# A change to a kernel

A Trainium2 kernel in raw Bass. Each change is traced through the code before it is run; then its result is given, and at the end why.

## The inputs

From the reference program:

~~~python
kernel_name = 'mk_perceiver_d2_seqx_r2_c9a521'
~~~

The reference program's inputs, by name, type and shape:

~~~text
x: float32 [8, 64, 512]
ctx_1024: float32 [8, 512, 512]
mask_BxS2_ik0: int32 [8, 512]
L0_xattn_ln_gamma: float32 [512]
L0_xattn_ln_beta: float32 [512]
L0_xattn_w_q: float32 [512, 1024]
L0_xattn_w_kv: float32 [512, 2048]
L0_xattn_w_out: float32 [1024, 512]
L0_xattn_b_out: float32 [512]
L0_xattn_gate: float32 [1]
L0_attn_Wq: float32 [512, 512]
L0_attn_Wk: float32 [512, 512]
L0_attn_Wv: float32 [512, 512]
L0_attn_Wo: float32 [512, 512]
L0_attn_W_gamma: float32 [16]
L0_attn_b_gamma: float32 [16]
L0_attn_W_lambda: float32 [16]
L0_attn_b_lambda: float32 [16]
L0_ffn_positions: int32 [512]
L0_ffn_theta: float32 [32]
L0_ffn_gamma1: float32 [512]
L0_ffn_gamma2: float32 [512]
L0_ffn_q_w: float32 [512, 1024]
L0_ffn_q_b: float32 [1024]
L0_ffn_k_w: float32 [512, 1024]
L0_ffn_k_b: float32 [1024]
L0_ffn_v_w: float32 [512, 1024]
L0_ffn_v_b: float32 [1024]
L0_ffn_o_w: float32 [1024, 512]
L0_ffn_o_b: float32 [512]
L0_ffn_router_w: float32 [512, 31]
L0_ffn_router_b: float32 [31]
L0_ffn_sh_w1: float32 [512, 512]
L0_ffn_sh_b1: float32 [512]
L0_ffn_sh_w2: float32 [512, 512]
L0_ffn_sh_b2: float32 [512]
L0_ffn_re_w1: float32 [31, 512, 512]
L0_ffn_re_b1: float32 [31, 512]
L0_ffn_re_w2: float32 [31, 512, 512]
L0_ffn_re_b2: float32 [31, 512]
L1_xattn_Wq: float32 [512, 512]
L1_xattn_bq: float32 [512]
L1_xattn_Wk: float32 [512, 512]
L1_xattn_bk: float32 [512]
L1_xattn_Wv: float32 [512, 512]
L1_xattn_bv: float32 [512]
L1_xattn_Wo: float32 [512, 512]
L1_xattn_bo: float32 [512]
L1_attn_Wq: float32 [512, 512]
L1_attn_Wk: float32 [512, 512]
L1_attn_Wv: float32 [512, 512]
L1_attn_Wo: float32 [512, 512]
L1_attn_Wig: float32 [512, 4]
L1_attn_big: float32 [4]
L1_attn_Wfg: float32 [512, 4]
L1_attn_bfg: float32 [4]
L1_attn_norm_w: float32 [4, 128]
L1_attn_Wdown: float32 [512, 512]
L1_ffn_gate_w: float32 [512, 16]
L1_ffn_gate_b: float32 [16]
L1_ffn_w1: float32 [16, 512, 704]
L1_ffn_b1: float32 [16, 704]
L1_ffn_w3: float32 [16, 512, 704]
L1_ffn_b3: float32 [16, 704]
L1_ffn_w2: float32 [16, 704, 512]
L1_ffn_b2: float32 [16, 512]
L1_ffn_sw1: float32 [512, 1408]
L1_ffn_sb1: float32 [1408]
L1_ffn_sw3: float32 [512, 1408]
L1_ffn_sb3: float32 [1408]
L1_ffn_sw2: float32 [1408, 512]
L1_ffn_sb2: float32 [512]
~~~

## The kernel

This version passes the check below. Parts that the changes do not touch are left out, as marked.

~~~python
from contextlib import ExitStack
import concourse.bass as bass
from concourse import mybir
import numpy as np
P = 128
F32 = mybir.dt.float32
F32R = mybir.dt.float32r
I32 = mybir.dt.int32
U32 = mybir.dt.uint32
ALU = mybir.AluOpType
ACT = mybir.ActivationFunctionType
AX_X = mybir.AxisListType.X
NSEQ, SEQ, DIM, CTX = 8, 64, 512, 512
TOK = NSEQ * SEQ
NT = TOK // P
KT = DIM // P
HEADS = 16
# ... lines 18 to 23 left out
CAP = TOK
# ... lines 25 to 39 left out
for _name, _w in [("b_out", 512), ("gate", 1), ("W_gamma", 16), ("b_gamma", 16), ("W_lambda", 16),
                  ("b_lambda", 16), ("gamma1", 512), ("gamma2", 512), ("o_b", 512), ("sh_b2", 512),
                  ("router_b", E0), ("bo", 512), ("norm_w", 512), ("b_ifg", 8), ("sb2", 512), ("gate_b", E1)]:
# ... lines 43 to 47 left out
        self.queue, self.emit, self.after = queue, emit, after
        self.awaited, self.count = False, None
class Queue:
    def __init__(self, sem):
        self.sem, self.steps = sem, []
    def __call__(self, emit, *after):
# ... lines 54 to 56 left out
        self.steps.append(step)
        return step
    def number(self):
        n = 0
        for s in self.steps:
# ... lines 62 to 72 left out
    def _run(self, eng, at, seen):
        while at < len(self.steps):
            s = self.steps[at]
            if isinstance(s, EndIf):
                return at
            self._wait(eng, s.after, seen)
            if isinstance(s, BeginIf):
# ... lines 80 to 87 left out
            if isinstance(s, Transfer):
# ... lines 89 to 93 left out
    def _skip(self, eng, begin, end, seen):
        before, skipped = self.steps[begin].reached, self.steps[end].reached - self.steps[begin].reached
# ... lines 96 to 100 left out
        for s in self.steps[begin:end]:
            if isinstance(s, Transfer) and s.stand_in is None and not s.local:
                streams.setdefault(id(s.stream), []).append(s)
            elif isinstance(s, Transfer) and s.stand_in and self.steps[begin].inner:
# ... lines 105 to 110 left out
class BeginIf(Step):
    inner = False
class EndIf(Step):
# ... lines 114 to 117 left out
class Transfer(Step):
# ... lines 119 to 124 left out
def transfer(issuer, stream, emit, *after):
    t = Transfer(issuer, stream, emit, [s for s in after if s is not None])
    for s in t.after:
        s.awaited = True
    issuer.steps.append(t)
    return t
class Ring:
    def __init__(self, buffers):
        self.buffers, self.read, self.n = buffers, [None] * len(buffers), 0
        self.closed = ()
    def take(self, i=None):
        if i is None:
            while self.n % len(self.buffers) in self.closed:
                self.n += 1
            i = self.n % len(self.buffers)
            self.n += 1
        return i, self.buffers[i], self.read[i]
    def free(self, i, step):
        self.read[i] = step
def build_program(nc, A, out_dram):
    ctx = ExitStack()
    def sbuf(name, shape, dt=F32):
        return ctx.enter_context(nc.sbuf_tensor(name, shape, dt))
    x = sbuf("x_tok", [P, NT, DIM])
    xn = sbuf("xn_tok", [P, NT, DIM])
# ... lines 150 to 168 left out
    banks = [ctx.enter_context(nc.psum_tensor(f"bank{i}", [P, 512], F32)) for i in range(8)]
    def sem(name):
        return ctx.enter_context(nc.semaphore(name))
# ... lines 172 to 176 left out
    def row(name, j=0, n=None):
        a, w = ROWS[name]
        return rows[:, a + j:a + j + (w if n is None else n)]
# ... lines 180 to 198 left out
    def stage_end():
        last = [next(s for s in reversed(q.steps) if not isinstance(s, (BeginIf, EndIf))) for q in compute]
        fence.clear()
        fence.extend(last)
        for q in compute:
            q(lambda e: e.nop(), *last)
    fence = []
    class only_if:
        def __init__(self, flag, *after, inner=False):
            self.flag, self.after, self.inner = flag, after, inner
        def __enter__(self):
            for q in compute + (sp,):
                for a in self.after:
                    a.awaited = True
                q.steps.append(BeginIf(q, self.flag, list(self.after)))
                q.steps[-1].inner = self.inner
        def __exit__(self, *exc):
            for q in compute + (sp,):
                q.steps.append(EndIf(q, None, []))
# ... lines 218 to 232 left out
    wring = Ring(wslots)
# ... lines 234 to 292 left out
    rows_stream, load_rows = Stream(sem("s_rows")), []
    cleared_streams = {layer: Stream(sem(f"s_cleared{layer}")) for layer in (0, 1)}
    def load_late():
        load_rows.append(transfer(sp, rows_stream,
# ... lines 297 to 302 left out
    def inverse_root(dst, src, eps, *after):
        a = dve(lambda e: e.tensor_scalar(dst, src, eps, None, ALU.add), *after)
        a = act(lambda e: e.activation(dst, dst, ACT.Sqrt), a)
        return dve(lambda e: e.reciprocal(dst, dst), a)
    def layer_norm(i, src, dst, slot, *after):
        return layer_scale(i, src, dst, slot, layer_statistics(i, src, slot, *after))
    def layer_statistics(i, src, slot, *after):
        st = norm_small[:, slot, i, :]
        a = dve(lambda e: e.bn_stats(st[:, 0:6], src[:, i, :]), *after)
        a = dve(lambda e: e.bn_aggr(st[:, 6:8], st[:, 0:6]), a)
        a = dve(lambda e: e.tensor_scalar(st[:, 8:9], st[:, 7:8], EPS_LN, None, ALU.add), a)
        return act(lambda e: e.activation(st[:, 8:9], st[:, 8:9], ACT.Sqrt), a)
    def layer_scale(i, src, dst, slot, a):
        st = norm_small[:, slot, i, :]
        r = dve(lambda e: e.reciprocal(st[:, 8:9], st[:, 8:9]), a)
        return dve(lambda e: e.tensor_scalar(dst[:, i, :], src[:, i, :], st[:, 6:7], st[:, 8:9],
                                             ALU.subtract, ALU.mult), r)
    def rms_norm(i, src, dst, gamma, *after):
# ... lines 321 to 325 left out
        r = inverse_root(st[:, 1:2], st[:, 0:1], EPS_LN, a)
        return dve(lambda e: e.scalar_tensor_tensor(out=dst[:, i, :], in0=src[:, i, :], scalar=st[:, 1:2],
                                                    in1=gamma, op0=ALU.mult, op1=ALU.mult), r, load_rows[0])
    squared = [None]
    class FeatureMajor:
        def __init__(self, src, dst, ring, affine=False):
            self.src, self.dst, self.ring, self.affine = src, dst, ring, affine
            self.banks = [ring.take() for _ in range(KT)]
        def tile(self, i, written):
            for k, (_, bank, free) in enumerate(self.banks):
# ... lines 336 to 338 left out
        def finish(self):
            dst, done = self.dst, []
            for k, (bi, bank, _) in enumerate(self.banks):
# ... lines 342 to 350 left out
                done.append(c)
            return done
    def to_feature_major(src, dst, ring, written, affine=False):
        f = FeatureMajor(src, dst, ring, affine)
        for i in range(NT):
            f.tile(i, written[i])
        return f.finish()
    def multiply(srcT, nk, weights, ring, finish, *after):
        out = []
        for i in range(NT):
# ... lines 361 to 366 left out
            out.append(f)
# ... lines 368 to 370 left out
    def multiply_and_normalise(srcT, nk, weights, finish, norm, src, *after):
        written, normed = [], []
        f = FeatureMajor(src, xnT, Ring(banks[4:8]))
        for i, step in multiply(srcT, nk, weights, Ring(banks[0:3]), finish, *after):
            written.append(step)
            normed.append(norm(i, step))
            if i > 0:
                f.tile(i - 1, normed[i - 1])
        f.tile(NT - 1, normed[NT - 1])
        return written, normed, f.finish()
    ctx_stream = Stream(sem("s_ctx"))
    mask_streams = [Stream(sem("s_mask0")), Stream(sem("s_mask1"))]
    def cross_attention(layer, head_dim, scale, load_weights, q_affine, masked, meanwhile=None):
        parts = HEADS * head_dim // DIM
        tiles = HEADS * head_dim // P
        steps, pairs = parts * NSEQ, HEADS // 2 // parts
        L = Layout(SPLIT_ARENA)
# ... lines 388 to 390 left out
        if layer == 1:
            assert L.at <= EXPERTS_END
            L = Layout(EXPERTS_END)
# ... lines 394 to 396 left out
        prob = [xn[:, i, :] for i in range(2)]
        probT = [xn[:, i, :].rearrange("p (a b) -> p a b", a=CTX // P) for i in range(2, 4)]
        keep = [L(CTX) for _ in range(2)] if masked else None
        banks_p, banks_s = Ring(banks[0:3]), Ring(banks[3:5])
        banks_t, banks_o = Ring(banks[5:6]), Ring(banks[6:8])
# ... lines 402 to 404 left out
        def split_tile(dst, src, k, *after):
            high, low = dst
            a = act(lambda e: e.copy(high[:, k, :], src[:, k, :]), *after)
            return dve(lambda e: e.tensor_tensor(low[:, k, :], src[:, k, :], high[:, k, :], ALU.subtract), a, *after)
# ... lines 409 to 440 left out
        def kv_groups(c):
            done, part = [], c // NSEQ
            ctx2 = split_ctx[c % 2]
            def key_group(m):
# ... lines 445 to 453 left out
                done.append(o)
                kv_read[c] = s
            def value_group(t):
# ... lines 457 to 465 left out
                done.append(o)
# ... lines 467 to 471 left out
        def plain_groups(ring):
            done = kv_ready[0] = []
            w_k, w_v = first_weights
            def key_group(m):
# ... lines 476 to 478 left out
                done.append(act(lambda e: e.activation(kT[0][:, m, :], bank[:, :], ACT.Identity, bias=col("bk", m)),
                                s, load_cols))
                ring.free(bi, done[-1])
            def value_group(t):
# ... lines 483 to 485 left out
                done.append(act(lambda e: e.copy(v[0][:, t, :], bank[:, :]), s))
# ... lines 487 to 489 left out
        def enter(steps, stores):
            entered.extend(steps)
# ... lines 492 to 503 left out
        if layer == 0:
            groups = enter([], [])
            meanwhile()
            for g in groups:
                g()
        def attend(w_q, xnT_ready):
            zero = [pool(lambda e, z=z: e.memset(z, 0.0)) for z in qblk]
            q_done, s = [], None
            for m in range(tiles):
# ... lines 513 to 521 left out
                q_done.append(c)
# ... lines 523 to 531 left out
            blk_ring, score_ring, prob_ring, probT_ring = Ring(qblk), Ring(scores), Ring(prob), Ring(probT)
            def unit_scores(c, u):
# ... lines 534 to 543 left out
                ready = kv_ready[c] if u == 0 else ()
                s = pe(lambda e: e.matmul(bank[:, :], blk[r0:r1 + head_dim, :], kT[c % 2][r0:r1 + head_dim, m, :],
                                          start=True, stop=True), a, sfree, *ready)
# ... lines 547 to 605 left out
            order = [(c, u) for c in range(steps) for u in range(pairs)]
            todo, last_o = [], None
            for n in range(len(order) + 2):
                c, u = order[n] if n < len(order) else (steps, pairs)
                if u == 0 and c + 1 < steps:
# ... lines 611 to 615 left out
                    if c + 2 < steps:
# ... lines 617 to 632 left out
                if c + 2 < steps:
# ... lines 634 to 637 left out
            for i in range(SPLIT_SLOT, NW):
                wring.free(i, kv_read[steps - 1])
            return qT, last_o
        return attend if layer == 0 else (plain_groups, enter, attend)
    def pipeline(items):
        second = fourth = result = None
        for item in items + [None, None]:
            third = second() if second else None
            second = item() if item else None
            after_third = third() if third else None
            if fourth:
                result = fourth()
            fourth = after_third
        return result
# ... lines 652 to 676 left out
    def finish_plain(i, bank, s):
        return dve(lambda e: e.tensor_tensor(x[:, i, :], bank[:, :], x[:, i, :], ALU.add), s)
    b2_stream = Stream(sem("s_b2"))
    class Experts:
        def __init__(self, layer, n, chosen, hidden_tiles, last_rows, L):
# ... lines 682 to 699 left out
            self.gather_ring = Ring(list(range(4)))
# ... lines 701 to 710 left out
        def route(self, weight, bias, srcT, src_ready, ring):
# ... lines 712 to 718 left out
            a = dve(lambda e: e.tensor_tensor(aff, r3, over_middle(bias, NT), ALU.add), s, load_rows[0])
            ring.free(bi, a)
            a = dve(lambda e: e.tensor_reduce(red, aff, AX_X, ALU.max), a)
            a = dve(lambda e: e.tensor_tensor(aff, aff, over_last(red, n), ALU.subtract), a)
# ... lines 723 to 743 left out
        def place(self, routed, ring):
# ... lines 745 to 767 left out
            a = dve(lambda e: e.tensor_tensor(self.rest_gate, top3, self.first_gate, ALU.subtract), a)
# ... lines 769 to 827 left out
        def run(self, weights, activate, L, first_weights, then=None, meanwhile=None):
# ... lines 829 to 834 left out
            assert L.at <= (ARENA - 4 * DIM if meanwhile is None else EXPERTS_END)
            ids_i = self.ids.bitcast(I32)
            ring_t, ring_up, ring_down = Ring(banks[0:2]), Ring(banks[2:6]), Ring(banks[6:8])
            gather_ring, out_ring, long_ring = self.gather_ring, Ring(list(range(3))), Ring(list(range(3)))
            tok_ring, hid_ring = Ring(self.tokT), Ring(self.hid)
            stage_end()
# ... lines 841 to 862 left out
            def up(ex, w_up, tokT, tok_ready, hid, hid_free, width):
                per_bank = 512 // width
                done = []
                for m0 in range(0, ht, per_bank):
                    ms = list(range(m0, min(ht, m0 + per_bank)))
                    got = []
                    for w in w_up:
# ... lines 870 to 874 left out
                        got.append((bi, bank, s))
                    for m in ms:
                        o, r = (m - m0) * width, self.rows_of[m]
                        done.append(activate(hid[0:r, m, :], m, r, width, [b[0:r, o:o + width] for _, b, _ in got],
# ... lines 879 to 884 left out
            def down(ex, chunk, hid, o, ready, w2, zeroed=None):
                bi, bank, free = ring_down.take()
                for m in range(ht):
                    r = self.rows_of[m]
                    s = pe(lambda e, m=m, r=r: e.matmul(bank[:, :], hid[0:r, m, o:o + P], w2.view[0:r, m, :],
                                                        start=(m == 0), stop=(m == ht - 1)), free, w2.landed, *ready)
                oi, _, ofree = out_ring.take()
                buf = self.out[oi]
                c = act(lambda e: e.copy(buf, bank[:, :]), s, ofree)
                ring_down.free(bi, c)
                if chunk == 0:
                    dst = expert_out[layer][ex * P:(ex + 1) * P, :]
                else:
                    row0 = ex * (CAP - P) + (chunk - 1) * P
                    dst = expert_rest[layer][row0:row0 + P, :]
                t = transfer(act, self.out_streams[oi], lambda e: e.dma_start(dst, buf), c, zeroed)
                out_ring.free(oi, t)
                return s
            got = self.ahead.pop(0)
            ti, tokT, tfree = tok_ring.take()
            tok_ready = transpose_rows(got, tokT, tfree)
            ahead = self.ahead
            pend = None
            for ex in range(self.n):
                w_up, w2 = first_weights[ex] if ex < len(first_weights) else weights(ex)
                hi, hid, hfree = hid_ring.take()
                done, s = up(ex, w_up, tokT, tok_ready, hid, hfree, P)
                tok_ring.free(ti, s)
                if ex + 3 < self.n:
                    ahead[ex + 3] = gather((ex + 3) * CHUNKS)
                if ex + 1 < self.n:
                    ti, tokT, tfree = tok_ring.take()
                    tok_ready = transpose_rows(ahead.pop(ex + 1), tokT, tfree)
                if pend:
                    s = down(*pend[:-1])
                    pend[5].release(s)
                    hid_ring.free(pend[6], s)
                pend = (ex, 0, hid, 0, done, w2, hi)
            s = down(*pend[:-1])
            pend[5].release(s)
            added = [None] * NT
            def combine(table, at, gate, ring, streams, bufs, then, *after):
                for i in range(NT):
                    for k in range(self.chosen):
                        gi, _, free = ring.take()
                        buf = bufs[gi]
                        t = transfer(pool, streams[gi], lambda e, i=i, k=k, buf=buf: e.indirect_dma_start(
                            out=buf, out_offset=None, in_=table,
                            in_offset=bass.IndirectOffsetOnAxis(ap=at[:, i, k:k + 1], axis=0)),
                            free, self.at_ready, long_landed[gi] if ring is long_ring else None, *after)
                        t.local = ring is long_ring
                        if t.local:
                            long_landed[gi] = t
                        c = dve(lambda e, i=i, k=k, buf=buf: e.scalar_tensor_tensor(
                            out=x[:, i, :], in0=buf, scalar=gate[:, i, k:k + 1], in1=x[:, i, :], op0=ALU.mult,
                            op1=ALU.add), t, added[i])
                        added[i] = c
                        ring.free(gi, c)
                    if then:
                        then(i, c)
            def stored():
                return [t for t in out_ring.read if t is not None]
            with only_if(self.over[0:1, self.n:self.n + 1], self.over_ready):
                zero = self.b2
                a = dve(lambda e: e.memset(zero, 0.0))
                zeroed = transfer(sp, self.zero_stream, lambda e: e.dma_start(
                    expert_rest[layer].rearrange("(c p) d -> p c d", p=P),
                    zero.unsqueeze(1).to_broadcast([P, self.n * (CHUNKS - 1), DIM])), a)
                for ex in range(self.n):
                    with only_if(self.over[0:1, ex:ex + 1], inner=True):
                        w_up, w2 = weights(ex)
                        free = s
                        for c in range(1, CHUNKS):
                            o = (c - 1) * P
                            tok_ready = transpose_rows(gather_long(ex * CHUNKS + c),
                                                       self.tokT_long[:, :, o:o + P], free, long_ring)
                        done, _ = up(ex, w_up, self.tokT_long, tok_ready, self.hid_long, free, 3 * P)
                        for c in range(1, CHUNKS):
                            s = down(ex, c, self.hid_long, (c - 1) * P, done, w2, zeroed)
                        w2.release(s)
# ... lines 965 to 971 stand in the diff
            return added
    def layer0_cross_attention():
        small_reset()
        def key_value_weights(part):
            return Weight("L0_xattn_w_kv", part), Weight("L0_xattn_w_kv", 2 + part)
        a = []
        def normalise():
            a.extend(transfer(sp, Stream(sem(f"s_x{i}")), lambda e, i=i: e.dma_start(x[:, i, :], A["x"][:, i, :]))
                     for i in range(NT))
            for slot, src in enumerate((x, xn)):
                scaled = [layer_statistics(i, src, slot, a[i]) for i in range(NT)]
                a[:] = [layer_scale(i, src, xn, slot, scaled[i]) for i in range(NT)]
        attend = cross_attention(0, 64, 64 ** -0.5, key_value_weights, False, False, normalise)
        w_q = [Weight("L0_xattn_w_q", c) for c in range(2)]
        load_late()
        xnT_ready = to_feature_major(xn, xnT, Ring(banks[4:8]), a, affine=True)
        oT, o_ready = attend(w_q, xnT_ready)
        w_out = [Weight("L0_xattn_w_out", c) for c in range(2)]
        tanh_gate = small_buf("tanh_gate", 1)
        tg = act(lambda e: e.activation(tanh_gate[:, :], row("gate"), ACT.Tanh), load_rows[0])
        def finish_gated(i, bank, s):
            a = dve(lambda e: e.tensor_tensor(xn[:, i, :], bank[:, :], row("b_out"), ALU.add), s, load_rows[0])
            return dve(lambda e: e.scalar_tensor_tensor(out=x[:, i, :], in0=xn[:, i, :], scalar=tanh_gate[:, 0:1],
                                                        in1=x[:, i, :], op0=ALU.mult, op1=ALU.add), a, tg)
        ready = multiply_and_normalise(oT, 8, w_out, finish_gated, lambda i, a: layer_norm(i, x, xn, 0, a), xn,
                                       o_ready)
        stage_end()
        return ready
    def layer0_linear_attention(ready):
        x_ready, xn_ready, xnT_ready = ready
        small_reset()
        W = {n: Weight("L0_attn_" + n, 0) for n in ("Wk", "Wq", "Wv", "Wo")}
        ring = Ring(banks)
        L = Layout()
        qT, vT, k_tok, yT = L(KT, TOK), L(KT, TOK), L(NT, DIM), L(KT, TOK)
        ksq = L(NT, DIM)
        done = self_attention_inputs(W, {}, {"Wk": k_tok}, ring, xnT_ready)
        G = NT * HEADS
        g = {n: small_buf("g_" + n, G) for n in ("n2", "rn", "sum", "kbar", "zg", "zl", "log", "one_rho", "L", "minus_L", "tmp")}
        def by_head(buf):
            return buf[:, :, :].rearrange("p i (h d) -> p (i h) d", h=HEADS)
        a = pool(lambda e: e.tensor_tensor(ksq[:, :, :], k_tok[:, :, :], k_tok[:, :, :], ALU.mult), done["Wk"])
        a = dve(lambda e: e.tensor_reduce(g["n2"][:, :], by_head(ksq), AX_X, ALU.add), a)
        a = act(lambda e: e.activation(g["rn"][:, :], g["n2"][:, :], ACT.Sqrt), a)
        a = dve(lambda e: e.tensor_scalar(g["rn"][:, :], g["rn"][:, :], 1e-12, None, ALU.max), a)
        a = dve(lambda e: e.reciprocal(g["rn"][:, :], g["rn"][:, :]), a)
        k_ready = dve(lambda e: e.tensor_tensor(by_head(k_tok), by_head(k_tok), over_last(g["rn"], 32), ALU.mult), a)
        a = dve(lambda e: e.tensor_reduce(g["sum"][:, :], by_head(k_tok), AX_X, ALU.add), k_ready)
        done = self_attention_inputs(W, {"Wq": qT, "Wv": vT}, {}, ring, xnT_ready)
        def gate_logit(dst, w, b, a):
            d3 = dst[:, :].rearrange("p (i h) -> p i h", i=NT)
            s3 = g["sum"][:, :].rearrange("p (i h) -> p i h", i=NT)
            a = dve(lambda e: e.tensor_tensor(d3, s3, over_middle(row(w), NT), ALU.mult), a, load_rows[0])
            return dve(lambda e: e.scalar_tensor_tensor(out=d3, in0=d3, scalar=1.0 / 32, in1=over_middle(row(b), NT),
                                                        op0=ALU.mult, op1=ALU.add), a)
        b = gate_logit(g["zg"], "W_gamma", "b_gamma", a)
        a = gate_logit(g["zl"], "W_lambda", "b_lambda", a)
        a = act(lambda e: e.activation(g["zl"][:, :], g["zl"][:, :], ACT.Exp), a)
        b = act(lambda e: e.activation(g["zg"][:, :], g["zg"][:, :], ACT.Exp, scale=-1.0), b)
        a = dve(lambda e: e.tensor_scalar(g["zl"][:, :], g["zl"][:, :], 1.0, None, ALU.add), a)
        b = dve(lambda e: e.tensor_scalar(g["zg"][:, :], g["zg"][:, :], 1.0, None, ALU.add), b)
        a = dve(lambda e: e.tensor_tensor(g["tmp"][:, :], g["zl"][:, :], g["zg"][:, :], ALU.mult), a, b)
        b = dve(lambda e: e.reciprocal(g["one_rho"][:, :], g["tmp"][:, :]), a)
        b = dve(lambda e: e.tensor_scalar(g["one_rho"][:, :], g["one_rho"][:, :], -1.0, 1.0, ALU.mult, ALU.add), b)
        a = act(lambda e: e.activation(g["log"][:, :], g["tmp"][:, :], ACT.Ln), a)
        bi, bank, free = ring.take()
        s = pe(lambda e, bank=bank: e.matmul(bank[:, 0:G], upto[:, :], g["log"][:, :], start=True, stop=True), a, free,
               upto_ready)
        minus_ready = dve(lambda e, bank=bank: e.tensor_copy(g["minus_L"][:, :], bank[:, 0:G]), s)
        L_ready = dve(lambda e: e.tensor_scalar(g["L"][:, :], g["minus_L"][:, :], -1.0, None, ALU.mult), minus_ready)
        ring.free(bi, minus_ready)
        k_ready = pool(lambda e: e.tensor_tensor(by_head(k_tok), by_head(k_tok), over_last(g["one_rho"], 32), ALU.mult),
                       b, k_ready)
        ring_a, ring_l, ring_y = Ring(banks[0:3]), Ring(banks[3:6]), Ring(banks[6:8])
        decay_ring = Ring([L(KT, P) for _ in range(4)])
        def values(i, r, j, di, dec, ready):
            yi, ybank, yfree = ring_y.take()
            for hm in range(KT):
                h = 4 * hm + j
                s = pe(lambda e, hm=hm, h=h: e.matmul(ybank[r:r + 32, hm * P:(hm + 1) * P],
                                                      k_tok[:, i, 32 * h:32 * h + 32], dec[:, hm, :],
                                                      start=True, stop=True), ready, k_ready, yfree)
# ... lines 1054 to 1084 left out
        y_ready = pipeline([lambda i=i, j=j: scores(i, j) for i in range(NT) for j in range(4)])
        ready = multiply_and_normalise(yT, 4, [W["Wo"]], finish_plain, lambda i, a: rms_norm(
            i, xn, xn, row("gamma1"), layer_norm(i, x, xn, 0, a)), xn, y_ready)
        stage_end()
        return ready
    def layer0_self_attention(ready):
        x_ready, xn_ready, xnT_ready = ready
        small_reset()
        W = {n: Weight("L0_ffn_" + n, 0) for n in ("q1", "q2", "k1", "k2")}
        W_v = [Weight("L0_ffn_v", c) for c in range(2)]
        W_o = [Weight("L0_ffn_o", c) for c in range(2)]
        L = Layout()
        attn_out = xn
# ... lines 1098 to 1100 left out
        rope_ring = Ring([[L(DIM) for _ in range(4)]])
        soft_ring = Ring([L(KT, P) for _ in range(3)])
        probT_ring = Ring([L(KT, P) for _ in range(2)])
# ... lines 1104 to 1129 left out
        ring = Ring(banks)
# ... lines 1131 to 1133 left out
        for wa, wb, o1, o2, ba, bb in (("q1", "q2", q1, q2, "q_b1", "q_b2"), ("k1", "k2", k1, k2, "k_b1", "k_b2")):
            for m in range(KT):
                ai, abank, free = ring.take()
                s1 = project_into(abank[:, :], W[wa], m * P, P, lambda k: xnT[:, k, :], free, *xnT_ready)
                bi, bbank, free = ring.take()
                s2 = project_into(bbank[:, :], W[wb], m * P, P, lambda k: xnT[:, k, :], free, *xnT_ready)
                W[wa].release(s1)
                W[wb].release(s2)
# ... lines 1142 to 1156 left out
                c5 = dve(lambda e, m=m, o1=o1, tc=tc: e.tensor_tensor(o1[:, m, :], o1[:, m, :], tc, ALU.subtract), c1,
# ... lines 1158 to 1169 left out
        stage_end()
        oT = L(8, TOK)
        mx, sm = small_buf("mx", 4, 4), small_buf("sm", 4, 4)
        ring_s, ring_t, ring_o = Ring(banks[0:3]), Ring(banks[3:5]), Ring(banks[5:8])
# ... lines 1174 to 1222 left out
        o_ready = pipeline([lambda n=n: scores(n, n // 4, n % 4) for n in range(NT * 4)])
        def finish_attention(i, bank, s):
            a = dve(lambda e: e.tensor_tensor(attn_out[:, i, :], bank[:, :], xn[:, i, :], ALU.add), s)
            return dve(lambda e: e.tensor_tensor(attn_out[:, i, :], attn_out[:, i, :], row("o_b"), ALU.add), a)
        an = q1
        ready = multiply_and_normalise(oT, 8, W_o, finish_attention, lambda i, a: rms_norm(
            i, attn_out, an, row("gamma2"), a), an, o_ready)
        stage_end()
        return ready
    def layer0_experts(ready):
        ao_ready, an_ready, anT_ready = ready
# ... lines 1234 to 1245 left out
        L = Layout()
        attn_out, an, anT = xn, L(NT, DIM), xnT
        ring = Ring(banks)
        for i in range(NT):
# ... lines 1250 to 1252 left out
            x_ready = pool(lambda e, i=i: e.tensor_tensor(x[:, i, :], x[:, i, :], row("sh_b2"), ALU.add), a)
        experts = Experts(0, E0, TOP0, HT0, P, L)
        gates_ready = experts.route(router_w, row("router_b"), anT, anT_ready, Ring(banks[7:8]))
# ... lines 1256 to 1258 left out
        up_ring, down_ring = Ring(banks[0:4]), Ring(banks[4:8])
        down_ring.free(3, gates_ready[0])
        h_ready = []
        for m in range(KT):
            bi, bank, free = up_ring.take()
            s = project_into(bank[:, :], W_sh[0], m * P, P, lambda k: anT[:, k, :], free)
            h_ready.append(act(lambda e, m=m, bank=bank: e.activation(hid[:, m, :], bank[:, :], ACT.Gelu,
                                                                      bias=col("sh_b1", m)), s))
            up_ring.free(bi, h_ready[-1])
        W_sh[0].release(s)
        keys, values = plain_groups(up_ring)
        for g in keys:
            g()
        experts.place(gates_ready, down_ring)
        for i in range(NT):
            bi, bank, free = down_ring.take()
            s = project_tokens(bank[:, :], lambda k, i=i: hid[:, k, i * P:(i + 1) * P], W_sh[1], 0, DIM, free,
                               *h_ready)
            c = dve(lambda e, i=i, bank=bank: e.tensor_tensor(x[:, i, :], bank[:, :], x[:, i, :], ALU.add), s,
                    x_ready)
            down_ring.free(bi, c)
        W_sh[1].release(s)
        experts.second_bias("L0_ffn_re_b2", down_ring)
        for g in values:
            g()
        experts.list_tokens(up_ring)
        def activate(h, m, rows_, cols_, views, ready, ex, hfree):
            return act(lambda e: e.activation(h, views[0], ACT.Gelu, bias=col("re_b1", HT0 * ex + m)), *ready, hfree)
        f = FeatureMajor(xn, xnT, Ring(banks[4:8]))
        X = {}
        groups = []
        def second_context(steps, stores):
            groups.extend(enter(steps, stores))
            X["Wq"] = Weight("L1_xattn_Wq", 0)
            for _ in range(KT):
                groups.pop(0)()
        def normalise(i, a):
            normed.append(layer_norm(i, x, xn, 0, a))
            groups.pop(0)()
        normed = []
        experts.run(weights, activate, Layout(mark), first_weights,
                    normalise, second_context)
        for i in range(NT):
            f.tile(i, normed[i])
        xnT_ready = f.finish()
        stage_end()
        return X, attend, xnT_ready
    def layer1_cross_attention(ready):
        X, attend, xnT_ready = ready
        small_reset()
        oT, o_ready = attend([X["Wq"]], xnT_ready)
        X["Wo"] = Weight("L1_xattn_Wo", 0)
        def finish_bias(i, bank, s):
            a = dve(lambda e: e.tensor_tensor(xn[:, i, :], bank[:, :], row("bo"), ALU.add), s)
            return dve(lambda e: e.tensor_tensor(x[:, i, :], xn[:, i, :], x[:, i, :], ALU.add), a)
        ready = multiply_and_normalise(oT, 4, [X["Wo"]], finish_bias, lambda i, a: layer_norm(i, x, xn, 0, a), xn,
                                       o_ready)
        stage_end()
        return ready
    def layer1_lstm(ready):
        x_ready, xn_ready, xnT_ready = ready
        small_reset()
        W = {n: Weight("L1_attn_" + n, 0) for n in ("Wq", "Wk", "Wv", "Wo", "Wifg", "Wdown")}
        L = Layout()
        qT, kT, v_tok, o_tok, h_tok = L(4, TOK), L(4, TOK), L(NT, DIM), L(NT, DIM), L(NT, DIM)
        ring = Ring(banks)
        NH, CAP = 4, 15.0
        ifg = small_buf("ifg", NT, 8)
        bi, bank, free = ring.take()
        for i in range(NT):
            s = project_tokens(bank[:, i * 8:(i + 1) * 8], lambda k, i=i: xnT[:, k, i * P:(i + 1) * P], W["Wifg"], 0, 8,
                               free, *xnT_ready)
        W["Wifg"].release(s)
        b3 = bank[:, 0:8 * NT].rearrange("p (i x) -> p i x", i=NT)
        a = dve(lambda e: e.tensor_tensor(ifg, b3, over_middle(row("b_ifg"), NT), ALU.add), s)
        ring.free(bi, a)
        a = act(lambda e: e.activation(ifg, ifg, ACT.Tanh, scale=1.0 / CAP), a)
        ifg_ready = dve(lambda e: e.tensor_scalar(ifg, ifg, CAP, None, ALU.mult), a)
        lsf = small_buf("lsf", NT, NH)
        a = act(lambda e: e.activation(lsf, ifg[:, :, 4:8], ACT.Exp, scale=-1.0), ifg_ready)
        a = dve(lambda e: e.tensor_scalar(lsf, lsf, 1.0, None, ALU.add), a)
        a = act(lambda e: e.activation(lsf, lsf, ACT.Ln), a)
        bi, bank, free = ring.take()
        s = pe(lambda e, bank=bank: e.matmul(bank[:, 0:NT * NH], upto[:, :], lsf.rearrange("p i h -> p (i h)"),
                                             start=True, stop=True), a, free)
        nlf, gj = small_buf("nlf", NT, NH), small_buf("gj", NT, NH)
        nlf_ready = dve(lambda e, bank=bank: e.tensor_copy(nlf.rearrange("p i h -> p (i h)"), bank[:, 0:NT * NH]), s)
# ... lines 1346 to 1356 stand in the diff
        ring_g, ring_s, ring_t, ring_h = Ring(banks[0:2]), Ring(banks[2:4]), Ring(banks[4:6]), Ring(banks[6:8])
        top, gate_top, row_sum, norm = (small_buf(n, NT, NH) for n in ("top", "gate_top", "row_sum", "norm"))
        head_stats = small_buf("head_stats", NT * NH, 6)
        head_mv, head_rstd = small_buf("head_mv", NT * NH, 2), small_buf("head_rstd", NT * NH)
        mask_h = over_middle(mask_ij[:, :], NH)
        def gates_and_scores(i):
            gi, gbank, gfree = ring_g.take()
            for h in range(NH):
                s = broadcast_rows(gbank[:, h * P:(h + 1) * P], gj[:, i, h:h + 1], gj_ready, gfree)
            si, sbank, sfree = ring_s.take()
            for h in range(NH):
                s2 = pe(lambda e, h=h: e.matmul(sbank[:, h * P:(h + 1) * P], qT[:, h, i * P:(i + 1) * P],
                                                kT[:, h, i * P:(i + 1) * P], start=True, stop=True),
                        sfree, done["Wq"], done["Wk"])
            di, D, dfree = D_ring.take()
            g3, s3 = (b[:, :].rearrange("p (a b) -> p a b", a=NH) for b in (gbank, sbank))
            a = dve(lambda e: e.tensor_tensor(D, g3, mask_h, ALU.add), s, dfree)
            ring_g.free(gi, a)
            a = dve(lambda e: e.tensor_reduce(top[:, i, :], D, AX_X, ALU.max), a)
            a = dve(lambda e: e.tensor_scalar(top[:, i, :], top[:, i, :], -1.0, None, ALU.mult), a)
            for h in range(NH):
                d = act(lambda e, h=h: e.activation(D[:, h, :], D[:, h, :], ACT.Exp, bias=top[:, i, h:h + 1]), a)
            a = dve(lambda e: e.tensor_tensor(gate_top[:, i, :], top[:, i, :], nlf[:, i, :], ALU.add), a)
            m = act(lambda e: e.activation(gate_top[:, i, :], gate_top[:, i, :], ACT.Exp), a)
            return lambda: weighted(i, di, D, si, s3, d, m, s2)
        def weighted(i, di, D, si, s3, d, m, s2):
            ci, C, cfree = C_ring.take()
            a = dve(lambda e: e.scalar_tensor_tensor(out=C, in0=s3, scalar=128 ** -0.5, in1=D, op0=ALU.mult,
                                                     op1=ALU.mult), d, s2, cfree)
            c_ready = a
            D_ring.free(di, a)
            ring_s.free(si, a)
            a = dve(lambda e: e.tensor_reduce(row_sum[:, i, :], C, AX_X, ALU.add), a)
            a = dve(lambda e: e.scalar_tensor_tensor(out=norm[:, i, :], in0=row_sum[:, i, :], scalar=-1.0,
                                                     in1=row_sum[:, i, :], op0=ALU.mult, op1=ALU.max), a)
            a = dve(lambda e: e.tensor_tensor(norm[:, i, :], norm[:, i, :], gate_top[:, i, :], ALU.max), a, m)
            a = dve(lambda e: e.tensor_scalar(norm[:, i, :], norm[:, i, :], 1e-6, None, ALU.add), a)
            rn = dve(lambda e: e.reciprocal(norm[:, i, :], norm[:, i, :]), a)
            return lambda: transposed(i, ci, C, c_ready, rn)
        def transposed(i, ci, C, c_ready, rn):
            ti, tbank, tfree = ring_t.take()
            for h in range(NH):
                s = pe(lambda e, h=h: e.transpose(tbank[:, h * P:(h + 1) * P], C[:, h, :], ident[:, :]), c_ready,
                       tfree)
            C_ring.free(ci, s)
            ui, CT, ufree = CT_ring.take()
            c = act(lambda e: e.copy(CT, tbank[:, :].rearrange("p (a b) -> p a b", a=NH)), s, ufree)
            ring_t.free(ti, c)
            return lambda: hidden(i, ui, CT, c, rn)
        def hidden(i, ui, CT, c, rn):
            hi, hbank, hfree = ring_h.take()
            for h in range(NH):
                s = pe(lambda e, h=h: e.matmul(hbank[:, h * P:(h + 1) * P], CT[:, h, :],
                                               v_tok[:, i, h * P:(h + 1) * P], start=True, stop=True), c, hfree,
                       done["Wv"])
            CT_ring.free(ui, s)
            h3 = h_tok[:, i, :].rearrange("p (a b) -> p a b", a=NH)
            a = dve(lambda e: e.tensor_tensor(h3, hbank[:, :].rearrange("p (a b) -> p a b", a=NH),
                                              over_last(norm[:, i, :], P), ALU.mult), s, rn)
            ring_h.free(hi, a)
# ... lines 1417 to 1439 stand in the diff
        x_ready, a, xnT_ready = ready
        small_reset()
        gate_w = Weight("gate_w", 0)
        L = Layout()
        ring = Ring(banks)
        SLOT1 = HT1 * DIM
        slots1 = [L(SLOT1) for _ in range(3)]
        slots1 += [wmem[:, i * SLOT1:(i + 1) * SLOT1] for i in range(NW * SLOT // SLOT1)]
        entered = list(fence)
        streams1 = [Stream(sem(f"s_expert{i}")) for i in range(len(slots1))]
        ring1 = Ring(slots1)
        class Expert1Weight:
            def __init__(self, name, ex):
                self.i, buf, read = ring1.take()
                assert read != "held", name
                if name == "w2":
                    self.view = buf.rearrange("p (k n) -> p k n", k=HT1)
                    full = (HT1 - 1) * DIM
                    transfer(sp, streams1[self.i], lambda e: e.dma_start(buf[:, 0:full], A["L1_w2_full"][ex]), read,
                             *entered)
                    self.landed = transfer(sp, streams1[self.i], lambda e: e.dma_start(
                        buf[0:LAST1, full:full + DIM], A["L1_w2_last"][ex]), read, *entered)
                else:
                    n = KT * INTER1
                    self.view = buf[:, 0:n].rearrange("p (k n) -> p k n", k=KT)
                    self.landed = transfer(sp, streams1[self.i], lambda e: e.dma_start(
                        buf[:, 0:n], A["L1_" + name][ex]), read, *entered)
                ring1.free(self.i, "held")
            def release(self, step):
                ring1.free(self.i, step)
        def weights(ex):
            return (Expert1Weight("w1", ex), Expert1Weight("w3", ex)), Expert1Weight("w2", ex)
        shared_weights = [[Weight("L1_ffn_" + n, gidx) for n in ("sw1", "sw3", "sw2")] for gidx in range(2)]
        first_weights = weights(0)
        experts = Experts(1, E1, TOP1, HT1, LAST1, L)
        gates_ready = experts.route(gate_w, row("gate_b"), xnT, xnT_ready, Ring(banks[7:8]))
        experts.store_rows(xn, *a)
        for i in range(NT):
            c = pool(lambda e, i=i: e.tensor_tensor(x[:, i, :], x[:, i, :], row("sb2"), ALU.add), *a)
        x_ready = c
        up_ring, down_ring = Ring(banks[0:4]), Ring(banks[4:8])
        down_ring.free(3, gates_ready[0])
        NHID = 8
        mark = L.at
        hid_ring = Ring([L(TOK) for _ in range(NHID)])
        shared_silu = [L(TOK) for _ in range(3)]
        silu_ring = Ring(shared_silu)
        def hidden_tile(w1, w3, j, b1, b3):
            ai, abank, afree = up_ring.take()
            s1 = project_into(abank[:, :], w1, j * P, P, lambda k: xnT[:, k, :], afree)
            bi, bbank, bfree = up_ring.take()
            s2 = project_into(bbank[:, :], w3, j * P, P, lambda k: xnT[:, k, :], bfree)
            ti, tmp, tfree = silu_ring.take()
            c1 = act(lambda e: e.activation(tmp, abank[:, :], ACT.Silu, bias=b1), s1, tfree)
            up_ring.free(ai, c1)
            hi, h, hfree = hid_ring.take()
            c2 = dve(lambda e: e.scalar_tensor_tensor(out=h, in0=bbank[:, :], scalar=b3, in1=tmp, op0=ALU.add,
                                                      op1=ALU.mult), s2, c1, hfree)
            up_ring.free(bi, c2)
            silu_ring.free(ti, c2)
            return hi, h, c2, s2
        def down1(parts):
            for i in range(NT):
                bi, bank, free = down_ring.take()
                for n, (hi, h, ready, w2, j) in enumerate(parts):
                    s = pe(lambda e, n=n, h=h, w2=w2, j=j, i=i, bank=bank: e.matmul(
                        bank[:, :], h[:, i * P:(i + 1) * P], w2.view[:, j, :],
                        start=(n == 0), stop=(n == len(parts) - 1)), free, ready, w2.landed)
                    if i == NT - 1:
                        hid_ring.free(hi, s)
                        w2.release(s)
                c = dve(lambda e, i=i, bank=bank: e.tensor_tensor(x[:, i, :], bank[:, :], x[:, i, :], ALU.add), s,
                        x_ready)
                down_ring.free(bi, c)
            return s
        pend = None
        for gidx in range(3):
            if gidx < 2:
                w1, w3, w2 = shared_weights[gidx]
            else:
                w1, w3, w2 = (Weight("L1_ffn_" + n, gidx) for n in ("sw1", "sw3", "sw2"))
            parts = []
            for j in range(4 if gidx < 2 else 3):
                t = 4 * gidx + j
                hi, h, ready, s = hidden_tile(w1, w3, j, col("sb1", t), col("sb3", t))
                parts.append((hi, h, ready, w2, j))
# ... lines 1526 to 1538 left out
        L = Layout(mark)
        expert_silu = Ring([L(3 * P) for _ in range(3)])
        def activate(h, m, rows_, cols_, views, ready, ex, hfree):
            ti, tmp, tfree = expert_silu.take()
            b1, b3 = col("b1", HT1 * ex + m, 1, 0, rows_), col("b3", HT1 * ex + m, 1, 0, rows_)
            a = act(lambda e: e.activation(tmp[0:rows_, 0:cols_], views[0], ACT.Silu, bias=b1), *ready, tfree)
            c = dve(lambda e: e.scalar_tensor_tensor(out=h, in0=views[1], scalar=b3, in1=tmp[0:rows_, 0:cols_],
                                                     op0=ALU.add, op1=ALU.mult), *ready, a, hfree)
# ... lines 1547 to 1577 left out
def lay_out(I):
# ... lines 1579 to 1633 left out
    row_values = {
# ... lines 1635 to 1638 left out
        "norm_w": I["L1_attn_norm_w"].reshape(-1),
# ... lines 1640 to 1655 left out
~~~

## The check

Each version is built for the chip and then run in the instruction-level simulator with its race detector on. The run must end, and the outputs must be finite and agree with the reference within bounds. A version can fail by a data race, a semaphore race, a deadlock, NaN or inf, wrong values, a read of memory that it has not written, or a refusal by the build. The simulator fills memory that was never written with NaN and refuses most reads of bytes that still belong to an earlier tile. The race detector takes semaphore waits and drains, with what follows from them, as order. Queue order serves between TensorE's matmuls and transposes, except in the row-tile case below; on another engine it does not order a compute instruction's write after an earlier compute instruction's read, whatever the distance. It also counts as data races, when nothing orders them, two engines on one PSUM bank and 32-partition quadrant, reads included; two matmuls from different row tiles of one tiling mode into one bank and quadrant; and two Pool instructions in which different Q7 cores both read or both write the same 16 partitions, the cores being counted from each operand's start partition. A wait on an engine's compute instruction covers its earlier compute instructions. Most reads of SBUF or PSUM bytes last written under another tensor's name are refused, padding included.

## Change 1, to the kernel above

~~~diff
--- before.py
+++ after.py
@@ -965,7 +965,7 @@
                 combine(expert_rest[layer], self.rest_at, self.rest_gate, long_ring, self.long_streams,
                         self.gather_long, None, zeroed, *stored())
             if meanwhile:
-                meanwhile([next(s for s in reversed(q.steps) if not isinstance(s, (BeginIf, EndIf)))
+                meanwhile([next(s for s in reversed(q.steps) if not isinstance(s, (BeginIf, EndIf, Transfer)))
                            for q in (pe, act, dve)], stored())
             combine(expert_out[layer], self.first_at, self.first_gate, gather_ring, self.gather_streams,
                         self.gather, then, *stored())
@@ -1346,11 +1346,14 @@
         ring.free(bi, nlf_ready)
         gj_ready = dve(lambda e: e.tensor_tensor(gj, ifg[:, :, 0:4], nlf, ALU.add), nlf_ready)
         done = self_attention_inputs(W, {"Wq": qT, "Wk": kT}, {"Wv": v_tok}, ring, xnT_ready)
+        gated = []
         for i in range(NT):
             bi, bank, free = ring.take()
             s = project_tokens(bank[:, :], lambda k, i=i: xnT[:, k, i * P:(i + 1) * P], W["Wo"], 0, DIM, free)
             o_done = act(lambda e, i=i, bank=bank: e.activation(o_tok[:, i, :], bank[:, :], ACT.Sigmoid), s)
             ring.free(bi, o_done)
+            gated.append(pool(lambda e, i=i: e.tensor_tensor(o_tok[:, i, :], o_tok[:, i, :], row("norm_w"), ALU.mult),
+                              o_done, load_rows[0]))
         W["Wo"].release(s)
         stage_end()
         D_ring, C_ring, CT_ring = (Ring([L(NH, P) for _ in range(2)]) for _ in range(3))
@@ -1417,23 +1420,22 @@
             for h in range(NH):
                 a2 = dve(lambda e, h=h: e.bn_stats(head_stats[:, i * NH + h, :], h3[:, h, :]), a)
             for h in range(NH):
-                a3 = dve(lambda e, h=h: e.bn_aggr(head_mv[:, i * NH + h, :], head_stats[:, i * NH + h, :]), a2)
-            return a3
-        h_stats = pipeline([lambda i=i: gates_and_scores(i) for i in range(NT)])
-        r = inverse_root(head_rstd[:, :], head_mv[:, :, 1], 1e-6, h_stats)
+                a = dve(lambda e, h=h: e.bn_aggr(head_mv[:, i * NH + h, :], head_stats[:, i * NH + h, :]), a2)
+            r = inverse_root(head_rstd[:, i * NH:(i + 1) * NH], head_mv[:, i * NH:(i + 1) * NH, 1], 1e-6, a)
+            for h in range(NH):
+                n = i * NH + h
+                a = dve(lambda e, h=h, n=n: e.tensor_scalar(h3[:, h, :], h3[:, h, :], head_mv[:, n, 0:1],
+                                                            head_rstd[:, n:n + 1], ALU.subtract, ALU.mult), r)
+            a = pool(lambda e: e.tensor_tensor(h_tok[:, i, :], h_tok[:, i, :], o_tok[:, i, :], ALU.mult), a,
+                     gated[i])
+            ho_ready.append(a)
+            return a
         ho_ready = []
-        for i in range(NT):
-            for h in range(NH):
-                hv, n = h_tok[:, i, h * P:(h + 1) * P], i * NH + h
-                a = dve(lambda e, hv=hv, n=n: e.tensor_scalar(hv, hv, head_mv[:, n, 0:1], head_rstd[:, n:n + 1],
-                                                              ALU.subtract, ALU.mult), r)
-            a = pool(lambda e, i=i: e.tensor_tensor(h_tok[:, i, :], h_tok[:, i, :], row("norm_w"), ALU.mult), a)
-            a = pool(lambda e, i=i: e.tensor_tensor(h_tok[:, i, :], h_tok[:, i, :], o_tok[:, i, :], ALU.mult), a)
-            ho_ready.append(a)
+        pipeline([lambda i=i: gates_and_scores(i) for i in range(NT)])
         hT = L(4, TOK)
-        hT_ready = to_feature_major(h_tok, hT, Ring(banks[4:8]), ho_ready)
-        stage_end()
-        ready = multiply_and_normalise(hT, 4, [W["Wdown"]], finish_plain, lambda i, a: layer_norm(i, x, xn, 0, a), xn)
+        hT_ready = to_feature_major(h_tok, hT, Ring(banks[0:4]), ho_ready)
+        ready = multiply_and_normalise(hT, 4, [W["Wdown"]], finish_plain, lambda i, a: layer_norm(i, x, xn, 0, a), xn,
+                                       *hT_ready)
         stage_end()
         return ready
     def layer1_experts(ready):
~~~

### Trace

1. Hunk by hunk.
Hunk 1: the step list handed to `meanwhile` for `(pe, act, dve)` now also skips `Transfer`; `stored()` is still passed.
Hunk 2: four Pool multiplies `o_tok[:, i, :] *= row("norm_w")`, kept in `gated`.
Hunk 3: `hidden(i)` now does the inverse root on 4-column slices, four `tensor_scalar` on `h3`, and one Pool multiply of `h_tok` by `o_tok`. The separate loop goes. `to_feature_major` moves from banks 4-7 to 0-3. One `stage_end()` goes and `*hT_ready` is passed instead.

2. Hunk 1. Does dropping a transfer lose cover of an expert store? The printed transfers issued on ACT in `run` are `t = transfer(act, self.out_streams[oi], ...)`, followed by `out_ring.free(oi, t)`. `stored()` returns the latest `t` for each of three buffers, with a stream per buffer. A new store into buffer oi follows the copy `c`, which waits `ofree`, the older store. So the three latest cover all of them. The ACT step now picked is a compute step, and it covers everything computed before it.

3. Can that step lie in a skipped `only_if`? Yes: the last ACT copy is in `down(ex, c, ...)` inside the inner block. Yes: `_skip` takes `self.steps[end].reached - self.steps[begin].reached`, so it accounts for the skipped compute count; most of its remaining lines are left out. That copy `c` is already awaited by `t`. The DVE entry of the same list is likewise a step in the block (the long `combine`), so the new entry is of a kind whose count is carried across. No cycle forms, because the step was emitted earlier.

4. Hunk 2, trip i=0: ACT writes `o_tok[:, 0, :]` from a bank by Sigmoid, giving `o_done`. Pool waits `o_done, load_rows[0]` and multiplies [128,512] by [128,512]. Both operands are SBUF, which GpSimd may read; PSUM is not touched. `norm_w` has width 512 in the rows and its load is waited for. Trip i=3 is the same on tile 3. The Pool instructions here all start at partition 0, so core k keeps partitions 16k to 16k+15. ACT's next write goes to another tile. The default `i=i` binds the index. `stage_end()` then has every compute queue wait on the last step of each.

5. Hunk 3, names. `ho_ready = []` stands after the function but before `pipeline(...)`, which makes the first call of `hidden`, so the closure finds it. In the lambdas `i` and `h3` are locals never rebound; `h` and `n` are bound by default.

6. Does `pipeline` reach all four tiles? Pass 0: gates 0. Pass 1: weighted 0, gates 1, transposed 0. Pass 2: weighted 1, gates 2, transposed 1, hidden 0. Pass 3: weighted 2, gates 3, transposed 2, hidden 1. Pass 4: weighted 3, transposed 3, hidden 2. Pass 5: hidden 3. `ho_ready` has four entries in order 0 to 3. Each wait names a step emitted earlier, so the new DVE-ACT-DVE trip inside `hidden` cannot close a cycle.

7. DVE chain in `hidden(2)`: product into `h3` is `a`; four `bn_stats` wait `a`, the last being `a2`; four `bn_aggr` wait `a2`, which covers the earlier three. `inverse_root` gets `head_rstd[:, 8:12]` and `head_mv[:, 8:12, 1]`, both [128,4], and waits the last aggregate. ACT Sqrt waits the add and the reciprocal waits Sqrt. The four `tensor_scalar` wait `r`, with n = 8 to 11. Is the in-place write ordered after the `bn_stats` read of `h3`? Yes, through `r`, then `a`, then `a2`. The VectorE page warns that a same-engine [P,1] result read without a wait is stale; here each such read has its wait.

8. Pool waits the last `tensor_scalar`, covering the four, and `gated[i]`. It forms h·(o·norm_w) where (h·norm_w)·o stood before. The product is the same apart from rounding. PE reads `h_tok` tile i only after `ho_ready[i]`.

9. Banks 0-3 are given through a new `Ring` whose `read` entries are None, while `ring_g` held banks 0-1 and `ring_s` banks 2-3. Can the transposes of tile 0 meet DVE still reading bank 1 or 3 for i=3? `ho_ready[0]` alone comes from hidden 0, which DVE runs before gates 3 and weighted 3, so that wait is not enough.
The PE queue closes it. Ahead of those transposes stand hidden 3's matmuls, `c, hfree`, where `c` is the ACT copy of CT. That copy waits the transposes of C, which wait `c_ready`, the DVE `scalar_tensor_tensor` reading `s3` for i=3. DVE's `D` add reading `gbank` for i=3 is earlier on DVE and covered. Banks 0 and 2 had earlier readers still. Since PE passed that wait first, all of 0-3 are drained.

10. Meanwhile hidden 3's DVE still reads bank 7 (`ring_h` slot 1). The new transposes use banks 0-3, so no shared bank arises. On the old banks 4-7 tile 0 could have met that read; the changed range avoids it.

11. The removed `stage_end()`. What did it order? First, the hT copies before the output matmuls: `*hT_ready` now carries the four steps of `done`, one per bank, into `multiply`. Its inner lines are left out, but the signature takes `*after`, and other callers rely on it with `o_ready` and `y_ready`. Second, banks 0-2 being rewritten: the copies that read banks 0-3 are exactly `hT_ready`.

12. Third, banks 4-7 for `FeatureMajor(src, xnT, Ring(banks[4:8]))`. Its first transposes wait `normed[0]`, a DVE step queued after hidden 3's read of bank 7, so 6-7 are covered. ACT's reads of 4-5 ended before `c`, which PE already waited for.

13. Fourth, `xn` and `xnT`. LSTM stages read only `xnT`, by PE projections before the earlier `stage_end`. `norm_small` slot 0 was last used in the preceding stage. `x` is updated by DVE from the matmul result and has no Pool user here. `hT = L(4, TOK)` is still allocated after the rings, in the same order, so space does not change. `Wdown` is released as before.

14. Weighing: no fault stands. The riskiest access is the PE write of banks 0-3 with no free step, closed by hidden 3's matmul wait `c, hfree` earlier on PE. The next is the multiply after the removed barrier, closed by `*hT_ready`. The residual doubt lies in the left-out bodies of `_skip`, `multiply` and `finish`. The forecast is a pass.

Verdict before the run: it passes the check (chance of passing: 90 in 100).

### Result

The version passed the check.

## Why change 1 passed

A near version failed with a data race:

~~~text
PsumBankConflict: PSUM bank conflict (core 0): DVE READ(bank6) and the earlier PE WRITE(bank6) both use PSUM bank 6, partitions 0-31, and nothing orders them: the earlier instruction is PE instruction #5192 and engine DVE is only synchronized with PE instructions through #5181.
Prior Instruction I-10033 :  PE Matmult out=[dt.float32@bank6_set+128:[[512, 128], [1, 128]]] in=[dt.float32@ident_set:[[128, 128], [1, 128]], dt.float32@arena_set+8960:[[23424, 128], [1, 128]]] start_tensor_calc=True stop_tensor_calc=True is_transpose=True tile_size=(128, 128) tile_position=(0, 0) 
[cut]
~~~

From that version to this one:

~~~diff
--- before.py
+++ after.py
@@ -1434,5 +1434,5 @@
         pipeline([lambda i=i: gates_and_scores(i) for i in range(NT)])
         hT = L(4, TOK)
-        hT_ready = to_feature_major(h_tok, hT, Ring(banks[4:8]), ho_ready)
+        hT_ready = to_feature_major(h_tok, hT, Ring(banks[0:4]), ho_ready)
         ready = multiply_and_normalise(hT, 4, [W["Wdown"]], finish_plain, lambda i, a: layer_norm(i, x, xn, 0, a), xn,
                                        *hT_ready)
~~~

The place most easily broken is the unguarded reuse of PSUM banks. `to_feature_major` is given a new `Ring` whose `read` entries are all `None`, so its transposes wait on `ho_ready`, not on the last readers of the banks.

In the near version the banks were 4 to 7, and `ring_h` held 6 and 7. `hidden(2)` has DVE read bank 6 and `hidden(3)` has it read bank 7. PE can run ahead: `ho_ready[0]` and `ho_ready[1]` come from earlier tiles, and the matmuls of `hidden(3)` do not wait for the bank 6 read of `hidden(2)`.

The message fits this. The write at `bank6_set+128` is the transpose of tile 1. Counting back from #5192 over tile 1 (three), tile 0 (four) and the matmuls of `hidden(3)` (four) gives #5181, likely the last matmul of `hidden(2)`, on which the DVE read waits.

With `Ring(banks[0:4])` the former users are `ring_g` and `ring_s`. Before any transpose PE must pass the `c` wait of `hidden(3)`. That ACT copy follows the transposes of C, which wait `c_ready`, the DVE read of `s3` for tile 3. The `gbank` reads are earlier on DVE.

The deciding rule, two engines on one bank and quadrant needing an order, comes from the check, the message and the Trainium skill's PSUM page.

On a chip. No chip run of this version is shown, and a pass in the simulator leaves that open.

The trace in hindsight. The forecast was right. Step 9 decided it, through `c, hfree` and `c_ready`. Step 10 is incomplete: it names only the bank 7 read of `hidden(3)`, while the near version's message shows bank 6, likely read by `hidden(2)`, also still pending. Its remark on the old banks likewise looks only at that one read. Steps 3 and 11 rest partly on the left-out bodies of `_skip`, `multiply` and `finish`; the pass settles those doubts for the simulator only. Step 12's closure for banks 6 and 7 holds, since `normed[0]` is queued on DVE after both `ring_h` reads. For banks 4 and 5 the last ACT read is the copy `c` of tile 3 itself, not one that ended before it, and PE has waited for that copy.

To carry over. When a barrier is removed or a stage starts on a new `Ring` with empty `read` entries, find for each bank its last reader and the wait already passed by PE that covers it; in a pipelined loop look at the last two tiles, not only the last.
